# A change to a kernel

A Trainium2 kernel in raw Bass. Each change is traced through the code before it is run; then its result is given, and at the end why.

## The inputs

From the reference program:

~~~python
kernel_name = 'mk_flamingo_gated_d1_seqx_r2_0bf9e9'
~~~

The reference program's inputs, by name, type and shape:

~~~text
x: float32 [16, 256, 1024]
ctx_512: float32 [16, 256, 256]
g_xattn: float32 [1]
g_ffn: float32 [1]
L0_ffn_w_cls: float32 [64, 1024]
L0_ffn_bias: float32 [64]
L0_ffn_w_gate_up: float32 [32, 1024, 1024]
L0_ffn_w_down: float32 [32, 512, 1024]
~~~

## The kernel

This version passes the check below. Parts that the changes do not touch are left out, as marked.

~~~python
from contextlib import ExitStack
import concourse.bass as bass
from concourse import mybir
F32 = mybir.dt.float32
F16 = mybir.dt.float16
I32 = mybir.dt.int32
U32 = mybir.dt.uint32
ALU = mybir.AluOpType
ACT = mybir.ActivationFunctionType
AXX = mybir.AxisListType.X
P = 128
D = 32
G = 4
KV = 8
NH = G * KV
S = 256
T2 = S // P
H = NH * D
KB = H // P
NROUTED = 32
NALL = 64
TOPK = 8
CAP = 512
CT = CAP // P
# ... lines 25 to 29 left out
XS_SCALE = 64.0
C_SCALE = 16.0
W_SCALE = 256.0
A_SCALE = 32.0
# ... lines 34 to 40 stand in the diff
BLOCK_ORDER = (1, 2, 3, 0)
Y_BANK = (4, 0, 2, 4)
FREE = 2
Y_FREE = 8
class Tally:
    def __init__(self, engine, sem, base=0):
        self.engine, self.sem, self.base, self.n = engine, sem, base, 0
    def add(self, instruction):
        instruction.then_inc(self.sem, 1)
        self.n += 1
        return self.base + self.n
    def wait(self, value=None):
        self.engine.wait_ge(self.sem, self.base + self.n if value is None else value)
    def close(self, steps):
        assert self.n == steps, (self.n, steps)
def gated_block_kernel(nc, x, ctx_512, g_xattn, g_ffn, w_cls, bias, w_gate_up, w_down, out, nb=16, ne=NROUTED):
# ... lines 57 to 68 left out
    with ExitStack() as whole:
# ... lines 70 to 72 left out
        def sem(name):
            return whole.enter_context(nc.semaphore(name))
# ... lines 75 to 78 left out
        first = ExitStack()
        stack.append(first)
        x1 = sb("x1", [P, T2, H])
# ... lines 82 to 85 left out
        cx = sb("cx", [P, T2, KV, D])
        kd = sb("kd", [P, T2, KV, 96], F16)
# ... lines 88 to 91 left out
        xn = sb("xn", [P, T2, H])
# ... lines 93 to 98 left out
        x2 = sb("x2", [P, T2, H])
        xs = sb("xs", [P, T2, 2, H], F16)
        xt = sb("xt", [P, 2, T2, KB, P], F16)
        wc = sb("wc", [P, KB, 2, NALL], F16)
        stats = sb("stats", [P, 2, T2, 2, 6])
        mv = sb("mv", [P, 2, T2, 2])
        veps = sb("veps", [P, 2, T2])
        rstd = sb("rstd", [P, 2, T2])
        nmr = sb("nmr", [P, 2, T2])
# ... lines 108 to 119 left out
        token = sb("token", [P, T2, TOPK])
# ... lines 121 to 138 left out
        coef = sb("coef", [P, T2, NROUTED])
        pos = sb("pos", [P, T2, NROUTED])
        place = sb("place", [P, T2, NROUTED])
        carry = sb("carry", [P, NROUTED])
        hot = sb("hot", [P, T2, TOPK, NROUTED])
        pick = sb("pick", [P, 2, T2, TOPK, NROUTED])
        picked = sb("picked", [P, 2, T2 * TOPK])
        dest = sb("dest", [P, 2, T2 * TOPK], I32)
        entry = sb("entry", [P, 2, T2 * TOPK, 2], I32)
# ... lines 148 to 173 left out
        x1_in, cx_in, xr_in = sem("x1_in"), sem("cx_in"), sem("xr_in")
# ... lines 175 to 178 left out
        lists_out = [sem("lists_out0"), sem("lists_out1")]
# ... lines 180 to 189 left out
        pool_order = sem("pool_order")
# ... lines 191 to 199 left out
        khi_ready = sem("khi_ready")
        kd_ready = sem("kd_ready")
        x_full = sem("x_full")
# ... lines 203 to 208 left out
        o_full, o_free = sem("o_full"), sem("o_free")
        x2_ready = sem("x2_ready")
        xhi_ready = sem("xhi_ready")
        xs_ready = sem("xs_ready")
# ... lines 213 to 218 stand in the diff
        gt_full, gt_free = sem("gt_full"), sem("gt_free")
        gu_full = sem("gu_full")
        sg_ready, a32_ready = sem("sg_ready"), sem("a32_ready")
        ahi_ready, alo_ready = sem("ahi_ready"), sem("alo_ready")
        y_full, y_free = sem("y_full"), sem("y_free")
        def on(b, lag):
            return not isinstance(b, int) or 0 <= b + lag < nb
        def at_step(b, n):
            return isinstance(b, int) and b == n
        def fills_of(step):
            lag = {"K": 1, "Q": 2, "M": 1, "X": -2, "L": -2, "C": -2}
# ... lines 230 to 234 left out
        def of_p(b, name):
            return nth_fill(b - 1, name)
# ... lines 237 to 257 left out
        def nth_norm1(b):
            return 2 * b - 2 + (max(0, 3 - b) if isinstance(b, int) else 0)
        def nth_norm2(b):
            return 2 * b + 5 - (max(0, b + 4 - nb) if isinstance(b, int) else 0)
        def loops(eng, step, hinted=None, lead=3):
            for b in range(-2, lead):
                step(b, b % 2)
            trips = (nb - 3 - lead) // 2
            with (nc.Fori(0, trips, engines=[hinted], hint_back_edge=True) if hinted else eng.Fori(0, trips)) as i:
                step(2 * i + lead, 1)
                step(2 * i + lead + 1, 0)
            for b in range(nb - 3, nb + 3):
# ... lines 270 to 275 stand in the diff
            step(0, 0, False)
            with eng.Fori(0, (ne - 4) // 2) as i:
                step(2 * i + 1, 1, False)
# ... lines 279 to 286 left out
        def _(sp):
            sp.dma_start(gates[:, 0:1], g_xattn.rearrange("(a b) -> a b", a=1).to_broadcast([P, 1])).then_inc(small_in, 16)
            sp.dma_start(gates[:, 1:2], g_ffn.rearrange("(a b) -> a b", a=1).to_broadcast([P, 1])).then_inc(small_in, 16)
            sp.dma_start(bias_b[:], bias.rearrange("(a b) -> a b", a=1).to_broadcast([P, NALL])).then_inc(small_in, 16)
# ... lines 291 to 293 left out
            def load_x(b):
                if not is_first(b):
                    sp.wait_ge(xq_ready, 2 * b)
                sp.dma_start(x1[:], x_v[b]).then_inc(x1_in, 16)
            def load_c(b):
                if not is_first(b):
                    sp.wait_ge(kd_ready, b)
                sp.dma_start(cx[:], c_v[b].rearrange("p t (k d) -> p t k d", d=D)).then_inc(cx_in, 16)
            def q_rows(b, par, hf):
                sp.wait_ge(qlo_ready, 4 * b + 2 * hf + 2)
                for c, src in ((0, qh), (1, qh), (2, ql)):
                    for g in range(G):
                        sp.dma_start(qs[32 * c:32 * c + 32, par, head(4 * hf, g):head(4 * hf, g) + 4, :],
                                     src[32 * g:32 * g + 32, hf]).then_inc(q_in[hf], 16)
            def load_v(b, par):
                if not (isinstance(b, int) and b < 2):
                    sp.wait_ge(v_full, 8 * (b - 1))
                for t in range(T2):
                    sp.dma_start(vf[:, par, t, :, 0:D],
                                 c_v[b][:, t].rearrange("p (k d) -> p k d", d=D)).then_inc(v_in, 16)
            def maxima_rows(b, par, hf):
# ... lines 315 to 317 left out
                for part in range(2):
                    sp.dma_start(qs[96 + part:97 + part, par, hs:hs + NH // 2, :],
                                 mrow[16 * part:16 * part + 16, hf, :]).then_inc(mrow_in[hf], 16)
# ... lines 321 to 324 left out
            def store_x2(b):
                sp.wait_ge(x2_ready, b + 1)
                sp.dma_start(o_v[b], x2[:]).then_inc(x2_out, 16)
            def store_pairs(b):
                sp.wait_ge(xs_ready, 2 * b + 2)
                sp.dma_start(pairs_v[b], xs[:].rearrange("p t a h -> p t (a h)")).then_inc(pairs_out, 16)
            def step(b, par):
# ... lines 332 to 351 left out
                if at_step(b, nb - 1):
                    sp.wait_ge(q_in[1], 192 * nb)
                    sp.wait_ge(x_full, of_p(nb - 1, "K1"))
                    for i in range(4):
                        weights(0, i)
                if at_step(b, nb):
                    sp.wait_ge(t_full, 32 * nb)
# ... lines 359 to 381 left out
            for half_out in lists_out:
                sp.wait_ge(half_out, 8 * T2 * TOPK * nb)
            sp.wait_ge(stage1, 4)
            sp.wait_ge(x2_out, 16 * nb)
            sp.wait_ge(pairs_out, 16 * nb)
# ... lines 387 to 410 left out
        def _(pool):
            def const(ins):
                ins.then_inc(pool_order, 1)
                pool_n[0] += 1
                pool.wait_ge(pool_order, pool_n[0])
# ... lines 416 to 440 left out
            n0 = pool_n[0]
            def carry_wait(n):
                pool.wait_ge(pool_order, n0 + n)
                pool.tensor_tensor(spare[:, 2:3], spare[:, 3:4], spare[:, 3:4], ALU.mult).then_inc(pool_order, 1)
            def power(which, n):
                pool.wait_ge(var_ready, n)
                pool.tensor_tensor(rstd[:, which], veps[:, which], half[:], ALU.pow).then_inc(rstd_ready, 1)
            def norm1(b):
                power(0, nth_norm1(b))
            def norm2(b):
                power(1, nth_norm2(b))
            def low_q(b, k):
                taken, n = q_taken(b, f"Q{k}")
                pool.wait_ge(taken, n)
                pool.tensor_tensor(ql[:, k // 2, 2 * (k % 2):2 * (k % 2) + 2], qf[:, k % 2],
# ... lines 456 to 463 stand in the diff
            def scatter(b, par, n0, n1):
                if n0 == 0:
# ... lines 466 to 472 stand in the diff
                        in_=entry[:, par, n, :], in_offset=None, bounds_check=NROUTED * CAP - 1,
# ... lines 474 to 484 stand in the diff
                        norm2(b - 1)
                    if kv == 3 and at_step(b, nb):
# ... lines 487 to 499 stand in the diff
                        low_q(b + 2, 3)
            loops(pool, step, lead=5)
            for half_out in lists_out:
                pool.wait_ge(half_out, 8 * T2 * TOPK * nb)
            pool.memset(slots[:], 0).then_inc(stage1, 1)
            pool.wait_ge(stage1, 4)
            pool.wait_ge(pairs_out, 16 * nb)
            pool.wait_ge(x2_out, 16 * nb)
            pool.wait_ge(xg_clear, 1)
            n0 += carries(nb + 3)
            def gather(e, par):
# ... lines 511 to 513 left out
                carry_wait(e if isinstance(e, int) and e < 2 else (CT + 1) * (e - 2) + 2)
                for c in range(CT):
                    pool.indirect_dma_start(
                        out=xg[:, c].rearrange("p a h -> p (a h)"), out_offset=None, in_=pairs,
                        in_offset=bass.IndirectOffsetOnAxis(ap=gslots[:, par, c, 0:1].bitcast(U32), axis=0),
                        bounds_check=ntok - 1, oob_is_err=False).then_inc(first_in[c] if is_first(e) else gathered, 16)
            def add(e, par, last):
                pool.wait_ge(slots_in[par], 8 * e + 16 if par == 0 else 8 * (e + 1))
                if not is_first(e):
                    pool.wait_ge(added, 16 * CT * e)
                for i, c in enumerate(BLOCK_ORDER):
                    pool.wait_ge(y_free, 8 * e + 2 * (i + 1) + Y_FREE)
                    carry_wait((CT + 1) * e + i + 3 - (max(0, e + 3 - ne) if isinstance(e, int) else 0))
                    pool.indirect_dma_start(
                        out=o_rows, out_offset=bass.IndirectOffsetOnAxis(ap=slots[:, par, c, 0:1].bitcast(U32), axis=0),
                        in_=ys[:, c, :], in_offset=None, bounds_check=ntok - 1, oob_is_err=False,
                        compute_op=ALU.add).then_inc(added, 16)
# ... lines 531 to 539 left out
        def _(act):
            act.wait_ge(small_in, 64)
            act.activation(tgate[:], gates[:], ACT.Tanh).then_inc(setup_act, 1)
            act.activation(wcpair[:, 0, :], wcraw, ACT.Copy, scale=W_SCALE).then_inc(setup_act, 1)
            act.wait_ge(consts, 2)
            def norm_q(b, t):
                if t == 0:
                    act.wait_ge(nmr_ready, nth_norm1(b))
                    if not is_first(b):
# ... lines 549 to 569 stand in the diff
                act.activation(ks[0:96, par, 4 * u:4 * u + 4, :].rearrange("p k s -> p (k s)"), ps_x16[x][0:96, :],
                               ACT.Copy).then_inc(x_free[x], 1)
            def q_stack(b, k):
                act.wait_ge(x_full, of_q(b, f"Q{k}"))
                if k % 2 == 0 and not is_first(b):
                    act.wait_ge(q_in[k // 2], 192 * b)
                if not (is_first(b) and k < 2):
                    act.wait_ge(qlo_ready, 4 * b + k - 1)
                x = x_bank(f"Q{k}", b - 2)
                rows = ps_x[x].rearrange("p (k s) -> p k s", k=2)
                act.activation(qh[:, k // 2, 2 * (k % 2):2 * (k % 2) + 2], rows, ACT.Copy)
                act.activation(qf[:, k % 2], rows, ACT.Copy).then_inc(x_free[x], 1)
            def m_rows(b, hf):
                act.wait_ge(x_full, fill_m(b, hf))
                if not is_first(b):
                    act.wait_ge(mrow_in[hf], 32 * b)
                x = x_bank(f"M{hf}", step_p(b, f"M{hf}"))
                act.activation(mrow[:, hf, :], ps_x16[x][0:32, 0:S], ACT.Copy).then_inc(x_free[x], 1)
            def x_stack(b, u):
                act.wait_ge(x_full, of_r(b, f"X{u}"))
                x = x_bank(f"X{u}", step_r(b, f"X{u}"))
                act.activation(xt[:, u % 2, u // 2].rearrange("p k s -> p (k s)"), ps_x16[x],
                               ACT.Copy).then_inc(x_free[x], 1)
            def router_exp(b):
                act.wait_ge(lneg_ready, b + 1)
                for t in range(T2):
                    act.activation(lexp[:, t], lg[:, t], ACT.Exp, bias=lneg[:, t:t + 1],
                                   scale=1.0 / (XS_SCALE * W_SCALE)).then_inc(lexp_ready, 1)
            def exps(b, kv, tt):
# ... lines 599 to 601 left out
                for pr in range(2):
                    act.wait_ge(t_full, 32 * b + 4 * kv + 2 * tt + pr + 1)
                    act.activation(prob[:, u, 512 * pr:512 * pr + 512], ps_t[:, pr], ACT.Exp,
                                   scale=1.0 / (XS_SCALE * C_SCALE * float(D) ** 0.5)).then_inc(t_free, 1)
            def take_heads(b, kv):
# ... lines 607 to 610 left out
                act.activation(ot[:, kv % 2], ps_v, ACT.Copy).then_inc(v_free, 1)
            def gu_hi(e, j, h):
# ... lines 613 to 616 left out
                act.activation(wgu[:, j % 2, h, 0], wraw[:, j, h * HALF:(h + 1) * HALF], ACT.Copy,
                               scale=W_SCALE).then_inc(wgu_hi, 1)
            def dn_hi(e, n2):
                act.wait_ge(w_in[FB + n2], 32 * (e + 1))
                if not is_first(e):
                    act.wait_ge(y_full, 8 * e)
                act.activation(wdn[:, n2, 0], wraw[:, FB + n2], ACT.Copy, scale=W_SCALE).then_inc(wdn_hi, 1)
            def step(b, par):
                for kv in range(KV):
                    if on(b, 0):
# ... lines 627 to 660 stand in the diff
            act.wait_ge(lexp_ready, 2 * nb)
            act.activation(tgate[:, 0:1], tgate[:, 1:2], ACT.Copy).then_inc(stage1, 1)
            act.wait_ge(stage1, 4)
            act.activation(tgate[:, 0:1], tgate[:, 1:2], ACT.Copy).then_inc(y_free, Y_FREE)
            def silu(e, j):
# ... lines 666 to 668 left out
                act.activation(sg[:, j % 2], ps_gu[:, j % 2, 0], ACT.Silu, scale=1.0 / (XS_SCALE * W_SCALE)).then_inc(sg_ready, 1)
            def act_hi(e, j):
# ... lines 671 to 674 left out
                act.activation(apair[:, 0, j], a32[:, j % 2], ACT.Copy).then_inc(ahi_ready, 1)
            def y_out(e, par, i, n2):
# ... lines 677 to 680 left out
                act.activation(ys[:, c, n2 * 512:(n2 + 1) * 512], psum[:, Y_BANK[i] + n2, :], ACT.Copy,
                               scale=slots[:, par, c, 1:2].bitcast(F32)).then_inc(y_free, 1)
# ... lines 683 to 700 left out
        def _(dve):
            setup = Tally(dve, dve_order)
            def link(ins, tally):
                tally.add(ins)
                tally.wait()
            dve.wait_ge(setup_act, 2)
            dve.tensor_copy(tg_at[:], tgate[:, 0:1]).then_inc(setup_dve, 1)
            dve.tensor_scalar(tg_ff[:], tgate[:, 1:2], ROUTE_SCALE / (A_SCALE * W_SCALE), None, ALU.mult).then_inc(setup_dve, 1)
            dve.scalar_tensor_tensor(out=wcpair[:, 1, :], in0=wcraw, scalar=W_SCALE, in1=wcpair[:, 0, :],
                                     op0=ALU.mult, op1=ALU.subtract).then_inc(setup_dve, 1)
            for u in range(2):
                dve.wait_ge(wc_t, u + 1)
                dve.tensor_copy(wc[:, :, u, :], ps_x16[0][:, 0:KB * NALL].rearrange("p (k e) -> p k e", k=KB)).then_inc(setup_dve, 1)
            dve.wait_ge(consts, 2)
# ... lines 715 to 724 stand in the diff
                    tally.add(dve.bn_aggr(mv[:, which, t], stats[:, which, t]))
                tally.wait()
                scale = XS_SCALE ** -2
                dve.tensor_scalar(veps[:, which], mv[:, which, :, 1], scale, LN_EPS * scale, ALU.mult, ALU.add).then_inc(var_ready, 1)
            def norm_shift(which, n):
# ... lines 730 to 738 stand in the diff
                                         in0=cx[:].rearrange("p t k d -> p (t k) d"), scalar=C_SCALE,
                                         in1=kd[:, :, :, 0:D].rearrange("p t k d -> p (t k) d"),
                                         op0=ALU.mult, op1=ALU.subtract).then_inc(kd_ready, 1)
            def maxima(b, kv, t):
                for pr in range(2):
                    n = 32 * b + 4 * kv + 2 * t + pr
                    dve.wait_ge(s_full, n + 1)
                    if kv % 4 == 0 and t == 0 and pr == 0 and not is_first(b):
# ... lines 747 to 750 left out
            def max_pairs(b, hf, tally):
                dve.wait_ge(s_free, 32 * b + 16 * (hf + 1))
                if not is_first(b):
                    dve.wait_ge(x_full, fill_m(b - 1, hf))
                src = mx[:, :, hf * 16:hf * 16 + 16]
                link(dve.tensor_scalar(mpair[:, hf, :, 0, :], src, -1.0 / M_SCALE, None, ALU.mult), tally)
                dve.scalar_tensor_tensor(out=mpair[:, hf, :, 1, :], in0=src, scalar=-1.0 / M_SCALE,
                                         in1=mpair[:, hf, :, 0, :], op0=ALU.mult, op1=ALU.subtract).then_inc(mpair_ready, 1)
            def heads_out(b, kv, tally):
                dve.wait_ge(o_full, 8 * b + kv + 1)
                link(dve.reciprocal(recip[:], ps_o[:, :, :, D]), tally)
                dve.tensor_tensor(at[:, :, G * kv:G * kv + G, :], ps_o[:, :, :, 0:D],
                                  recip[:].unsqueeze(3).to_broadcast([P, T2, G, D]), ALU.mult).then_inc(o_free, 1)
            def residual(b, tally):
                dve.wait_ge(xr_in, 16 * (b + 1))
                dve.wait_ge(o_free, 8 * (b + 1))
                if not is_first(b):
                    dve.wait_ge(x2_out, 16 * b)
                    dve.wait_ge(xs_ready, 2 * b)
# ... lines 770 to 778 stand in the diff
            def bc(ap, shape):
                return ap.to_broadcast(shape)
            def router_a(b, tally):
                x = x_bank("L", step_r(b, "L"))
                dve.wait_ge(x_full, of_r(b, "L"))
                dve.tensor_reduce(lg[:], ps_x[x][:, 0:2 * T2 * NALL].rearrange("p (t a e) -> p t e a", t=T2, a=2),
                                  AXX, ALU.add).then_inc(x_free[x], 1)
                dve.wait_ge(x_free[x], before("L", step_r(b, "L")) + 1)
                link(dve.tensor_reduce(lmax[:], lg[:], AXX, ALU.max), tally)
                dve.tensor_scalar(lneg[:], lmax[:], -1.0 / (XS_SCALE * W_SCALE), None, ALU.mult).then_inc(lneg_ready, 1)
            def router_b(b, tally):
                dve.wait_ge(lexp_ready, 2 * b + 2)
                link(dve.tensor_reduce(lsum[:], lexp[:], AXX, ALU.add), tally)
                link(dve.reciprocal(lrec[:], lsum[:]), tally)
                link(dve.tensor_tensor(score[:], lexp[:], bc(lrec[:].unsqueeze(2), [P, T2, NALL]), ALU.mult), tally)
                link(dve.tensor_tensor(biased[:], score[:], bc(bias_b[:].unsqueeze(1), [P, T2, NALL]), ALU.add), tally)
# ... lines 795 to 800 stand in the diff
                    tally.add(dve.max_index(topi[:, t], top[:, t], biased[:, t]))
                    tally.add(dve.match_replace(left[:, t], top[:, t], biased[:, t], -1e30))
                tally.wait()
                dve.tensor_tensor(mask[:], left[:], biased[:], ALU.not_equal).then_inc(mask_ready, 1)
                tally.add(dve.tensor_copy(topf[:], topi[:]))
            def router_w(b, tally):
                dve.wait_ge(mask_ready, b + 1)
                tally.wait()
                link(dve.tensor_tensor(wsel[:], score[:], mask[:], ALU.mult), tally)
                tally.add(dve.tensor_reduce(wsum[:, :, 0], wsel[:], AXX, ALU.add))
                tally.add(dve.tensor_reduce(wzero[:, :, 0], wsel[:, :, NROUTED:], AXX, ALU.add))
                tally.add(dve.tensor_tensor(hot[:].rearrange("p t k e -> p (t k) e"),
                                            bc(iota_e[:].unsqueeze(1), [P, T2 * TOPK, NROUTED]),
                                            bc(topf[:].rearrange("p t k -> p (t k)").unsqueeze(2), [P, T2 * TOPK, NROUTED]),
                                            ALU.is_equal))
                tally.wait()
                link(dve.tensor_scalar(wsum[:], wsum[:], ROUTE_EPS, None, ALU.add), tally)
                link(dve.reciprocal(wrec[:], wsum[:]), tally)
                link(dve.tensor_tensor(wzero[:], wzero[:], wrec[:], ALU.mult), tally)
                link(dve.tensor_scalar(wzero[:], wzero[:], ROUTE_SCALE, 1.0, ALU.mult, ALU.add), tally)
                link(dve.scalar_tensor_tensor(out=wfac[:, :, 0], in0=wzero[:, :, 0], scalar=tg_ff[:], in1=wrec[:, :, 0],
                                              op0=ALU.mult, op1=ALU.mult), tally)
                link(dve.tensor_tensor(coef[:], wsel[:, :, 0:NROUTED], bc(wfac[:], [P, T2, NROUTED]), ALU.mult), tally)
            def positions(b, tally):
                x = x_bank("C", step_r(b, "C"))
                dve.wait_ge(x_full, of_r(b, "C"))
# ... lines 827 to 837 stand in the diff
            def entries_b(b, par, tally):
                tally.wait()
                link(dve.tensor_reduce(picked[:], pick[:].rearrange("p w t k e -> p w (t k) e"), AXX, ALU.add), tally)
                if not (isinstance(b, int) and b < 2):
                    dve.wait_ge(lists_out[par], 8 * T2 * TOPK * (b - par))
                tally.add(dve.tensor_scalar(dest[:, par], picked[:, 0], NO_SLOT, None, ALU.add))
                tally.add(dve.tensor_copy(entry[:, par, :, 1].bitcast(F32), picked[:, 1]))
# ... lines 845 to 854 stand in the diff
                return orders(3) + own(3) * (b - 3)
            def gu_lo(e, j, h):
                dve.wait_ge(wgu_hi, 2 * FB * e + 2 * j + h + 1)
                dve.scalar_tensor_tensor(out=wgu[:, j % 2, h, 1], in0=wraw[:, j, h * HALF:(h + 1) * HALF], scalar=W_SCALE,
                                         in1=wgu[:, j % 2, h, 0], op0=ALU.mult, op1=ALU.subtract).then_inc(wgu_lo, 1)
            def dn_lo(e, n2):
                dve.wait_ge(wdn_hi, 2 * e + n2 + 1)
                dve.scalar_tensor_tensor(out=wdn[:, n2, 1], in0=wraw[:, FB + n2], scalar=W_SCALE, in1=wdn[:, n2, 0],
                                         op0=ALU.mult, op1=ALU.subtract).then_inc(wdn_lo, 1)
            def step(b, par):
                tally = Tally(dve, dve_order, orders(b))
                def scored(kv, t):
                    if kv == 0 and on(b, 0):
                        maxima(b, KV - 1, t)
                    if kv > 0 and on(b, 1):
# ... lines 870 to 887 stand in the diff
                    if kv >= 3 and on(b, 0):
# ... lines 889 to 912 stand in the diff
                        dve.wait_ge(v_full, 8 * nb)
                        dve.memset(xg[:], 0.0).then_inc(xg_clear, 1)
                tally.close(own(b))
            loops(dve, step, mybir.EngineType.DVE)
            dve.wait_ge(x_free[x_bank("C", nb + 1)], before("C", nb + 1) + 1)
# ... lines 918 to 922 left out
            def take_t(e, u):
                c, part = u // 2, u % 2
# ... lines 925 to 927 left out
            def gate_up(e, j):
# ... lines 929 to 933 left out
                dve.scalar_tensor_tensor(out=a32[:, j % 2], in0=ps_gu[:, j % 2, 1],
                                         scalar=A_SCALE / (XS_SCALE * W_SCALE), in1=sg[:, j % 2],
                                         op0=ALU.mult, op1=ALU.mult).then_inc(a32_ready, 1)
# ... lines 937 to 959 left out
        def _(pe):
# ... lines 961 to 975 left out
            def k_transpose(b, u):
                pe.wait_ge(kd_ready, b + 1)
                px = take_bank(f"K{u}", b - 1)
                for k in range(4):
                    for t in range(T2):
                        mm = pe.transpose(px[0:96, k * S + t * P:k * S + (t + 1) * P], kd[:, t, 4 * u + k, 0:96], ident[:])
                mm.then_inc(x_full, 1)
            def q_transpose(b, k):
# ... lines 984 to 991 left out
                mm.then_inc(x_full, 1)
            def m_transpose(b, hf):
# ... lines 994 to 997 left out
                mm.then_inc(x_full, 1)
# ... lines 999 to 1047 left out
            def x_transpose(b, u):
# ... lines 1049 to 1053 left out
                mm.then_inc(x_full, 1)
            def logits(b):
# ... lines 1056 to 1065 left out
                mm.then_inc(x_full, 1)
            def counts(b):
# ... lines 1068 to 1076 left out
                pe.matmul(px[:, 2 * n:3 * n], ones[:], m1, start=False, stop=True).then_inc(x_full, 1)
            def step(b, par):
# ... lines 1079 to 1085 left out
                        values(b - 1, 1 - par, kv + KV - 2, u)
                    if kv >= 2 and on(b, 0):
                        values(b, par, kv - 2, u)
                for kv in range(KV):
# ... lines 1090 to 1097 stand in the diff
                    if on(b, 0):
                        scores_t(b, par, kv, 1)
                    scored(kv, 1)
                    if kv < 3 and on(b, -1):
                        o_transpose(b - 1, kv + KV - 3)
                    if kv >= 3 and on(b, 0):
                        o_transpose(b, kv - 3)
                    valued(kv, 1)
                    if kv == 1 and on(b, 0):
# ... lines 1107 to 1112 stand in the diff
                        m_transpose(b + 1, 0)
                    if kv == 6 and on(b, -2):
                        counts(b - 2)
                    if kv == 7 and on(b, 2):
# ... lines 1117 to 1120 left out
            pe.wait_ge(x_free[x_bank("C", nb + 1)], before("C", nb + 1) + 1)
            pe.transpose(ps_x16[1][0:32, 0:P], ident[:, 0:32], ident[:]).then_inc(stage1, 1)
            def t_rows(e, u, skipped=0):
                c, part = u // 2, u % 2
# ... lines 1125 to 1244 left out
~~~

## The check

Each version is built for the chip and then run in the instruction-level simulator with its race detector on. The run must end, and the outputs must be finite and agree with the reference within bounds. A version can fail by a data race, a semaphore race, a deadlock, NaN or inf, wrong values, a read of memory that it has not written, or a refusal by the build. The simulator fills memory that was never written with NaN and refuses most reads of bytes that still belong to an earlier tile. The race detector takes semaphore waits and drains, with what follows from them, as order. Queue order serves between TensorE's matmuls and transposes, except in the row-tile case below; on another engine it does not order a compute instruction's write after an earlier compute instruction's read, whatever the distance. It also counts as data races, when nothing orders them, two engines on one PSUM bank and 32-partition quadrant, reads included; two matmuls from different row tiles of one tiling mode into one bank and quadrant; and two Pool instructions in which different Q7 cores both read or both write the same 16 partitions, the cores being counted from each operand's start partition. A wait on an engine's compute instruction covers its earlier compute instructions. Most reads of SBUF or PSUM bytes last written under another tensor's name are refused, padding included.

## Change 1, to the kernel above

~~~diff
--- before.py
+++ after.py
@@ -34,7 +34,7 @@
 M_SCALE = 32768.0
 VW = 2 * D
 NO_SLOT = float(1 << 20)
-FILLS = ["K0", "X1", "M1", "X2", "X3", "K1", "Q0", "L", "Q1", "M0", "Q2", "C", "Q3", "X0"]
+FILLS = ["K0", "X1", "K1", "M1", "X2", "X3", "Q0", "L", "Q1", "M0", "Q2", "C", "Q3", "X0"]
 Q_SLOT = {3: 0, 4: 1, 6: 2}
 CHUNKS = FB + 2
 HALF = 1024
@@ -213,6 +213,7 @@
         lneg_ready, lexp_ready = sem("lneg_ready"), sem("lexp_ready")
         mask_ready = sem("mask_ready")
         entry_ready = sem("entry_ready")
+        list_ready = sem("list_ready")
         stage1 = sem("stage1")
         wgu_hi, wgu_lo = sem("wgu_hi"), sem("wgu_lo")
         wdn_hi, wdn_lo = sem("wdn_hi"), sem("wdn_lo")
@@ -270,6 +271,8 @@
                 step(b, b % 2)
         def early(b):
             return isinstance(b, int) and b >= nb
+        def on_pool(b):
+            return not (isinstance(b, int) and b >= nb - 3)
         def is_first(b):
             return isinstance(b, int) and b == 0
         def loops2(eng, step):
@@ -456,8 +459,35 @@
                                    qh[:, k // 2, 2 * (k % 2):2 * (k % 2) + 2], ALU.subtract).then_inc(qlo_ready, 1)
             def carries(b):
                 if isinstance(b, int):
-                    return sum(on(i, -3) + (4 * on(i, -3) + 3 * on(i, -4)) * (not early(i)) for i in range(-2, b))
-                return carries(5) + 8 * (b - 5)
+                    return sum(on(i, -3) + (4 * on(i, -3) + 3 * on(i, -4) + N_LIST * on(i, -3)) * (not early(i))
+                               for i in range(-2, b))
+                return carries(5) + (8 + N_LIST) * (b - 5)
+            N_LIST = 10
+            def lists_of(b, par, part):
+                first = carries(b + 3) + (3 if on(b, -1) else 0) - (0 if part == 2 or not on(b, -1) else 2 - part)
+                n = [n0 + first + (0, 2, 7)[part]]
+                def link(ins):
+                    ins.then_inc(pool_order, 1)
+                    n[0] += 1
+                    pool.wait_ge(pool_order, n[0])
+                sums = pick[:].rearrange("p w t k e -> p (w t k) e")
+                picked_t = picked[:].rearrange("p w n -> p (w n)").unsqueeze(2)
+                if part == 0:
+                    pool.wait_ge(list_ready, b + 1)
+                    for w, src in ((0, place), (1, coef)):
+                        link(pool.tensor_tensor(pick[:, w], hot[:], src[:].unsqueeze(2).to_broadcast([P, T2, TOPK, NROUTED]),
+                                                ALU.mult))
+                elif part == 1:
+                    for half_e in (16, 8, 4, 2):
+                        link(pool.tensor_tensor(sums[:, :, 0:half_e], sums[:, :, 0:half_e], sums[:, :, half_e:2 * half_e], ALU.add))
+                    link(pool.tensor_tensor(picked_t, sums[:, :, 0:1], sums[:, :, 1:2], ALU.add))
+                else:
+                    if not (isinstance(b, int) and b < 2):
+                        pool.wait_ge(lists_out[par], 8 * T2 * TOPK * (b - par))
+                    link(pool.tensor_scalar(dest[:, par], picked[:, 0], NO_SLOT, None, ALU.add))
+                    link(pool.tensor_copy(entry[:, par, :, 1].bitcast(F32), picked[:, 1]))
+                    link(pool.tensor_copy(entry[:, par, :, 0], token[:].rearrange("p t k -> p (t k)")))
+                    pool.tensor_scalar(token[:], token[:], float(S), None, ALU.add).then_inc(entry_ready, 1)
             def paced(b, kv, n):
                 pool.wait_ge(v_full, 8 * b + kv - 2)
                 carry_wait(carries(b) + n)
@@ -466,7 +496,7 @@
                     if is_first(b):
                         pool.wait_ge(lists_set, 16)
                     pool.wait_ge(entry_ready, b + 1)
-                    carry_wait(carries(b + 3) + 3 * (on(b, -1) and not early(b + 3 if isinstance(b, int) else b)))
+                    carry_wait(carries(b + 3) + (3 * on(b, -1) + N_LIST) * on_pool(b))
                 for n in range(n0, min(n1, T2 * TOPK)):
                     pool.indirect_dma_start(
                         out=lists, out_offset=bass.IndirectOffsetOnAxis(ap=dest[:, par, n:n + 1].bitcast(U32), axis=0),
@@ -474,11 +504,17 @@
                         oob_is_err=False).then_inc(lists_out[par], 16)
             def step(b, par):
                 for kv in range(KV):
-                    if kv == 0 and on(b, 2):
+                    if kv < 3 and on(b, -4) and not early(b):
+                        if kv == 1 and on(b, 2):
+                            norm1(b + 2)
+                        paced(b, kv, kv + (0, 0, 3)[kv] + (0, 0, 0)[kv])
+                        scatter(b - 4, par, 10 + 2 * kv, 12 + 2 * kv)
+                    elif kv == 1 and on(b, 2):
                         norm1(b + 2)
-                    if kv < 3 and on(b, -4) and not early(b):
-                        paced(b, kv, kv)
-                        scatter(b - 4, par, 10 + 2 * kv, 12 + 2 * kv)
+                    if on(b, -3) and not early(b) and kv in (1, 2, 3):
+                        lists_of(b - 3, 1 - par, kv - 1)
+                    if kv == 4 and on(b, -1) and not early(b):
+                        norm2(b - 1)
                     if kv == 2 and at_step(b, nb):
                         scatter(b - 3, 1 - par, 0, 10)
                     if kv == 3 and on(b, -1) and early(b):
@@ -487,13 +523,11 @@
                         scatter(b - 3, 1 - par, 10, T2 * TOPK)
                     elif kv >= 3 and on(b, -3) and not at_step(b, nb):
                         if kv > 3 and not early(b):
-                            paced(b, kv, kv if on(b, -4) else kv - 3)
+                            paced(b, kv, kv + N_LIST if on(b, -4) else kv - 3 + N_LIST)
                         if at_step(b, nb - 1) or early(b):
                             scatter(b - 3, 1 - par, 3 * kv - 9, 3 * kv - 6 if kv < KV - 1 else T2 * TOPK)
                         else:
                             scatter(b - 3, 1 - par, 2 * kv - 6, 2 * kv - 4)
-                    if kv == 3 and on(b, -1) and not early(b):
-                        norm2(b - 1)
                     if kv in Q_SLOT and on(b, 2):
                         low_q(b + 2, Q_SLOT[kv])
                     if kv == 7 and on(b, 2):
@@ -549,21 +583,21 @@
                         act.wait_ge(x_full, of_q(b - 1, "Q3"))
                 act.activation(xq[:, t], x1[:, t], ACT.Identity, scale=rstd[:, 0, t:t + 1],
                                bias=nmr[:, 0, t:t + 1]).then_inc(xq_ready, 1)
-            def hi_k(b):
-                act.wait_ge(cx_in, 16 * (b + 1))
-                if not is_first(b):
-                    act.wait_ge(x_full, of_p(b - 1, "K1"))
-                for c in (0, 2):
-                    act.activation(kd[:, :, :, c * D:(c + 1) * D], cx[:], ACT.Copy, scale=C_SCALE).then_inc(khi_ready, 1)
-            def hi_x(b, t):
-                if t == 0:
+            def hi_k(b, c):
+                if c == 0:
+                    act.wait_ge(cx_in, 16 * (b + 1))
+                    if not is_first(b):
+                        act.wait_ge(x_full, of_p(b - 1, "K1"))
+                act.activation(kd[:, :, :, c * D:(c + 1) * D], cx[:], ACT.Copy, scale=C_SCALE).then_inc(khi_ready, 1)
+            def hi_x(b, t, c):
+                if t == 0 and c == 0:
                     act.wait_ge(nmr_ready, nth_norm2(b))
                     if not is_first(b):
                         act.wait_ge(x_full, of_r(b - 1, "X3"))
                         act.wait_ge(pairs_out, 16 * b)
-                for to in (xs[:, t, 0, :], xn[:, t]):
-                    act.activation(to, x2[:, t], ACT.Identity, scale=rstd[:, 1, t:t + 1],
-                                   bias=nmr[:, 1, t:t + 1]).then_inc(xhi_ready, 1)
+                to = xn[:, t] if c else xs[:, t, 0, :]
+                act.activation(to, x2[:, t], ACT.Identity, scale=rstd[:, 1, t:t + 1],
+                               bias=nmr[:, 1, t:t + 1]).then_inc(xhi_ready, 1)
             def k_stack(b, par, u):
                 act.wait_ge(x_full, of_p(b, f"K{u}"))
                 x = x_bank(f"K{u}", b - 1)
@@ -627,34 +661,49 @@
                         exps(b, kv, 0)
                     if kv == 0 and on(b, -2):
                         x_stack(b - 2, 0)
-                    if kv in (0, 3) and on(b, 1):
-                        k_stack(b + 1, 1 - par, kv // 3)
-                    if kv in Q_SLOT and on(b, 2):
-                        q_stack(b + 2, Q_SLOT[kv])
+                    if kv in (0, 1) and on(b, 1):
+                        k_stack(b + 1, 1 - par, kv)
+                    if kv == 2 and on(b, 2):
+                        norm_q(b + 2, 0)
+                    if kv == 3 and on(b, -2):
+                        x_stack(b - 2, 3)
+                    if kv == 4 and on(b, 2):
+                        hi_k(b + 2, 0)
+                        q_stack(b + 2, 1)
                     if kv == 5 and on(b, -1):
-                        hi_x(b - 1, 0)
+                        hi_x(b - 1, 0, 0)
+                    if kv == 5 and on(b, 2):
+                        hi_k(b + 2, 2)
+                    if kv == 6 and on(b, 1):
+                        m_rows(b + 1, 0)
+                    if kv == 6 and on(b, 2):
+                        q_stack(b + 2, 2)
+                    if kv == 7 and on(b, -1):
+                        hi_x(b - 1, 1, 1)
                     if on(b, 0):
                         exps(b, kv, 1)
                     if kv < 2 and on(b, -1):
                         take_heads(b - 1, kv + KV - 2)
                     if kv >= 2 and on(b, 0):
                         take_heads(b, kv - 2)
+                    if kv == 0 and on(b, -2):
+                        x_stack(b - 2, 1)
+                    if kv == 1 and on(b, 0):
+                        m_rows(b, 1)
+                    if kv == 1 and on(b, -2):
+                        x_stack(b - 2, 2)
+                    if kv == 2 and on(b, 2):
+                        norm_q(b + 2, 1)
+                    if kv == 3 and on(b, 2):
+                        q_stack(b + 2, 0)
+                    if kv == 4 and on(b, -2):
+                        router_exp(b - 2)
+                    if kv == 5 and on(b, -1):
+                        hi_x(b - 1, 0, 1)
+                    if kv == 6 and on(b, -1):
+                        hi_x(b - 1, 1, 0)
                     if kv == 7 and on(b, 2):
                         q_stack(b + 2, 3)
-                    if kv in (1, 2) and on(b, 2):
-                        norm_q(b + 2, kv - 1)
-                    if kv == 1 and on(b, 0):
-                        m_rows(b, 1)
-                    if kv < 3 and on(b, -2):
-                        x_stack(b - 2, kv + 1)
-                    if kv == 4 and on(b, -2):
-                        router_exp(b - 2)
-                    if kv == 5 and on(b, 1):
-                        m_rows(b + 1, 0)
-                    if kv == 5 and on(b, -1):
-                        hi_x(b - 1, 1)
-                    if kv == 3 and on(b, 2):
-                        hi_k(b + 2)
                     if kv >= 4 and at_step(b, nb + 2):
                         gu_hi(0, (kv - 4) // 2, kv % 2)
             loops(act, step, mybir.EngineType.Activation)
@@ -715,10 +764,10 @@
             dve.wait_ge(setup_dve, 5)
             def carry_wait(tally):
                 tally.add(dve.memset(spare[:, 0:1], 0.0))
-            def norm_stats(src, which, tally):
-                for t in range(T2):
-                    for c in range(2):
-                        tally.add(dve.bn_stats(stats[:, which, t, c], src[:, t, 512 * c:512 * c + 512]))
+            def norm_stats(src, which, t, tally):
+                for c in range(2):
+                    tally.add(dve.bn_stats(stats[:, which, t, c], src[:, t, 512 * c:512 * c + 512]))
+            def norm_var(which, tally):
                 tally.wait()
                 carry_wait(tally)
                 for t in range(T2):
@@ -730,9 +779,9 @@
                 dve.wait_ge(rstd_ready, n)
                 dve.scalar_tensor_tensor(out=nmr[:, which], in0=mv[:, which, :, 0], scalar=-1.0, in1=rstd[:, which],
                                          op0=ALU.mult, op1=ALU.mult).then_inc(nmr_ready, 1)
-            def stats_q(b, tally):
+            def stats_q(b, t, tally):
                 dve.wait_ge(x1_in, 16 * (b + 1))
-                norm_stats(x1, 0, tally)
+                norm_stats(x1, 0, t, tally)
             def low_k(b):
                 dve.wait_ge(khi_ready, 2 * b + 2)
                 dve.scalar_tensor_tensor(out=kd[:, :, :, D:2 * D].rearrange("p t k d -> p (t k) d"),
@@ -770,9 +819,9 @@
                 dve.scalar_tensor_tensor(out=x2[:].rearrange("p t h -> p (t h)"), in0=at[:].rearrange("p t h d -> p (t h d)"),
                                          scalar=tg_at[:], in1=xr[:].rearrange("p t h -> p (t h)"),
                                          op0=ALU.mult, op1=ALU.add).then_inc(x2_ready, 1)
-            def stats_x(b, tally):
+            def stats_x(b, t, tally):
                 dve.wait_ge(x2_ready, b + 1)
-                norm_stats(x2, 1, tally)
+                norm_stats(x2, 1, t, tally)
             def low_x(b, t):
                 dve.wait_ge(xhi_ready, 4 * b + 2 * t + 2)
                 dve.tensor_tensor(xs[:, t, 1], xn[:, t], xs[:, t, 0], ALU.subtract).then_inc(xs_ready, 1)
@@ -795,6 +844,10 @@
                 carry_wait(tally)
                 for t in range(T2):
                     tally.add(dve.max(top[:, t], biased[:, t]))
+                tally.wait()
+            def router_i(b, tally):
+                if not is_first(b):
+                    dve.wait_ge(entry_ready, b)
                 tally.wait()
                 carry_wait(tally)
                 for t in range(T2):
@@ -827,11 +880,16 @@
                 px = ps_x[x][:, 0:3 * NROUTED].rearrange("p (t e) -> p t e", t=3)
                 link(dve.tensor_tensor(pos[:], px[:, 0:2], bc(carry[:].unsqueeze(1), [P, T2, NROUTED]), ALU.add), tally)
                 dve.tensor_tensor(carry[:], px[:, 2], carry[:], ALU.add).then_inc(x_free[x], 1)
-            def entries_a(b, tally):
                 tally.wait()
                 link(dve.tensor_tensor(place[:], pos[:], bc(slot0[:].unsqueeze(1), [P, T2, NROUTED]), ALU.add), tally)
-                link(dve.scalar_tensor_tensor(out=place[:], in0=pos[:], scalar=float(CAP), in1=place[:],
-                                              op0=ALU.is_lt, op1=ALU.mult), tally)
+                dve.scalar_tensor_tensor(out=place[:], in0=pos[:], scalar=float(CAP), in1=place[:],
+                                         op0=ALU.is_lt, op1=ALU.mult).then_inc(list_ready, 1)
+            def entries_a(b, tally):
+                dve.wait_ge(list_ready, b + 1)
+                if not on_pool(b - 1):
+                    tally.wait()
+                else:
+                    dve.wait_ge(entry_ready, b)
                 for w, src in ((0, place), (1, coef)):
                     for t in range(T2):
                         tally.add(dve.tensor_tensor(pick[:, w, t], hot[:, t], bc(src[:, t].unsqueeze(1), [P, TOPK, NROUTED]), ALU.mult))
@@ -845,10 +903,10 @@
                 link(dve.tensor_copy(entry[:, par, :, 0], token[:].rearrange("p t k -> p (t k)")), tally)
                 dve.tensor_scalar(token[:], token[:], float(S), None, ALU.add).then_inc(entry_ready, 1)
                 dve.wait_ge(entry_ready, b + 1)
-            N_A, N_PAIRS, N_OUT, N_R1, N_R2, N_R3 = 7, 1, 1, 7, 25, 10
+            N_A, N_PAIRS, N_OUT, N_R1, N_R2, N_R3 = 7, 1, 1, 7, 26, 8
             def own(b):
                 return (N_A * on(b, 2) + N_PAIRS * (on(b, 0) + on(b, 1)) + N_OUT * (3 * on(b, -1) + 5 * on(b, 0))
-                        + N_R1 * on(b, -1) + N_R2 * on(b, -2) + N_R3 * on(b, -3))
+                        + N_R1 * on(b, -1) + N_R2 * on(b, -2) + N_R3 * (on(b, -3) and early(b)))
             def orders(b):
                 if isinstance(b, int):
                     return sum(own(i) for i in range(-2, b))
@@ -870,18 +928,24 @@
                         maxima(b + 1, kv - 1, t)
                 for kv in range(KV):
                     scored(kv, 0)
-                    if kv == 0 and on(b, 2):
-                        stats_q(b + 2, tally)
+                    if kv == 0 and early(b) and on(b, -3):
+                        entries_a(b - 3, tally)
+                        entries_b(b - 3, 1 - par, tally)
+                    if kv < 2 and on(b, 2):
+                        stats_q(b + 2, kv, tally)
                     if kv == 1 and on(b, 2):
-                        norm_shift(0, nth_norm1(b + 2))
-                    if kv == (0 if early(b) else 1) and on(b, -3):
-                        entries_a(b - 3, tally)
+                        norm_var(0, tally)
                     if kv == 3 and on(b, -1):
-                        stats_x(b - 1, tally)
+                        stats_x(b - 1, 0, tally)
                     if kv == 4 and on(b, -1):
-                        norm_shift(1, nth_norm2(b - 1))
-                    if kv == 6 and on(b, -1):
-                        low_x(b - 1, 0)
+                        norm_var(1, tally)
+                    if kv == 4 and on(b, -2):
+                        router_a(b - 2, tally)
+                    if kv == 6 and on(b, -2):
+                        router_i(b - 2, tally)
+                    if kv == 7 and on(b, -2):
+                        router_w(b - 2, tally)
+                        positions(b - 2, tally)
                     scored(kv, 1)
                     if kv < 3 and on(b, -1):
                         heads_out(b - 1, kv + KV - 3, tally)
@@ -889,24 +953,22 @@
                         heads_out(b, kv - 3, tally)
                     if kv == 0 and on(b, 0):
                         max_pairs(b, 1, tally)
-                    if kv == (0 if early(b) else 2) and on(b, -3):
-                        entries_b(b - 3, 1 - par, tally)
+                    if kv == 1 and on(b, 2):
+                        norm_shift(0, nth_norm1(b + 2))
                     if kv == 2 and on(b, -1):
                         residual(b - 1, tally)
-                    if kv == 3 and on(b, -2):
-                        router_a(b - 2, tally)
+                    if kv == 3 and on(b, -1):
+                        stats_x(b - 1, 1, tally)
                     if kv == 4 and on(b, 1):
                         max_pairs(b + 1, 0, tally)
-                    if kv == 4 and on(b, 2):
+                    if kv == 4 and on(b, -1):
+                        norm_shift(1, nth_norm2(b - 1))
+                    if kv == 5 and on(b, 2):
                         low_k(b + 2)
                     if kv == 5 and on(b, -2):
                         router_b(b - 2, tally)
-                    if kv == 6 and on(b, -1):
-                        low_x(b - 1, 1)
-                    if kv == 6 and on(b, -2):
-                        positions(b - 2, tally)
-                    if kv == 7 and on(b, -2):
-                        router_w(b - 2, tally)
+                    if kv >= 6 and on(b, -1):
+                        low_x(b - 1, kv - 6)
                     if kv >= 4 and at_step(b, nb + 2):
                         gu_lo(0, (kv - 4) // 2, kv % 2)
                     if kv == 0 and at_step(b, nb + 1):
@@ -1090,8 +1152,8 @@
                     if on(b, 0):
                         scores_t(b, par, kv, 0)
                     scored(kv, 0)
-                    if kv in (0, 3) and on(b, 1):
-                        k_transpose(b + 1, kv // 3)
+                    if kv == 0 and on(b, 1):
+                        k_transpose(b + 1, 0)
                     if kv in Q_SLOT and on(b, 2):
                         q_transpose(b + 2, Q_SLOT[kv])
                     valued(kv, 0)
@@ -1107,6 +1169,8 @@
                         m_transpose(b, 1)
                     if kv in (0, 1, 2) and on(b, -2):
                         x_transpose(b - 2, kv + 1)
+                    if kv == 0 and on(b, 1):
+                        k_transpose(b + 1, 1)
                     if kv == 3 and on(b, -2):
                         logits(b - 2)
                     if kv == 5 and on(b, 1):
~~~

### Trace

1. The diff, hunk by hunk.
 - `FILLS`: "K1" moves ahead of "M1" (order of the X banks, `x_full`, `x_free`).
 - New semaphore `list_ready` and new helper `on_pool`.
 - Pool: `carries` gains `N_LIST`=10; new `lists_of` works on `pick`, `picked`, `dest`, `entry`, `token` and increments `pool_order` and `entry_ready`.
 - Pool `scatter` and `step`: new `carry_wait` and `paced` counts; `norm1` and `norm2` move.
 - ACT: `hi_k` and `hi_x` are split into single activations; the step schedule is reordered.
 - DVE: `norm_stats` is split into per-`t` stats and `norm_var`; `router_i` is split out with an `entry_ready` wait; `positions` takes over the `place` arithmetic; `entries_a` gets new waits; `N_R2`=26, `N_R3`=8; the step is reordered.
 - PE: `k_transpose(b + 1, 1)` moves from kv 3 to the second half of kv 0.

2. Fill order. PE at kv 0 issues K0, then X1 (`x_transpose(b - 2, kv + 1)`), then K1; at kv 1 M1 then X2; at kv 2 X3. That is the new list order. ACT drains K0 and X1 at kv 0, K1 then M1 then X2 at kv 1, X3 and Q0 at kv 3, Q1 at kv 4, M0 and Q2 at kv 6, Q3 at kv 7. DVE drains L at kv 4 and C at kv 7. Each is drained after it is issued. The body of `take_bank` is not printed; nothing visible contradicts the order.

3. DVE tallies. `stats_q` 2+2 and `norm_var` 1+2 give `N_A`=7; `stats_x` gives `N_R1`=7 likewise. For R2: `router_a` 1, `router_b` 4+1+2=7, `router_i` 1+4+1=6, `router_w` 1+3+6=10, `positions` 2, together 26. For R3: `entries_a` 4, `entries_b` 4, together 8, counted only when `early(b)`. The symbolic `own(3)` has `early` false, as the loop body needs. `tally.close(own(b))` holds.

4. Do Pool's reads of `hot`, `coef` and `place` have a closed hand-over? `list_ready` is raised by the last `place` instruction, after the linked `coef`, and Pool waits `pool.wait_ge(list_ready, b + 1)`. For overwriting, `router_i` holds `dve.wait_ge(entry_ready, b)` before the next `hot`, `coef` and `place`. The last Pool list is nb-4; DVE's first, nb-3, waits `entry_ready` >= nb-3, so increments by the two engines do not mix. This closes.

5. ACT splits. `hi_k(b + 2, 0)` keeps its wait for `cx_in` and K1; c=2 follows on the same queue. `low_k` waits `khi_ready` 2b+2, both halves. `hi_x` keeps its waits at t=0, c=0, and `low_x` waits 4b+2t+2, which matches the issue order xs0, xn0, xs1, xn1. These close.

6. `pool_order` at step 3, the first with `on(b, -3)`, and without `on(b, -4)`. Every increment comes from Pool itself: `const`, `carry_wait` and `link`. `carries(3)`=0; counts below are above `n0`.
 - kv 1: part 0 has two links, starting from `(0, 2, 7)[0]`=0; count 2.
 - kv 2: part 1 has five links, starting from 2; count 7.
 - kv 3: part 2 has three links, starting from 7; count 10. The last `token` instruction raises `entry_ready` only.
 - kv 3 `scatter` at n0=0: `carry_wait(0 + (0 + 10) * 1)` waits 10, met; count 11.
 - kv 4 to 7: `paced(b, kv, kv - 3 + N_LIST)` waits 11, 12, 13, 14; count 15.
 `carries(4)` = 1 + 4 + 10 = 15, which agrees.

7. Step 4, the first with `on(4, -4)`. The call is `paced(b, kv, kv + (0, 0, 3)[kv] + (0, 0, 0)[kv])`, and `paced` runs `carry_wait(carries(b) + n)`, which waits `n0 + carries(b) + n` before its own incrementing instruction.
 - kv 0: n=0, waits 15; met; count 16. No list part runs, since parts sit at `kv in (1, 2, 3)`.
 - kv 1: n=1, waits 16; met; count 17.
 - kv 1: `lists_of(1, ..., 0)`. `first` = 15 + 3 - 2 = 16, so its two links wait 17 and 18 while the count rises to 18 and then 19. These waits lag by one, but cannot block. The two instructions write different halves of `pick`.
 - kv 2: `paced` comes before `lists_of` part 1. n = 2 + 3 = 5, so it waits 15 + 5 = 20. The count is at most 19.
 Could another engine supply the missing increment? The printed increments of `pool_order` are all Pool's own, and the next one in Pool's program is the instruction behind this very wait.

8. Is the 19 right? Issued in step 4 before the wait: `paced` at kv 0 (1), `paced` at kv 1 (1), two part-0 links (2), so 15 + 4 = 19. `power` raises `rstd_ready`, `low_q` raises `qlo_ready`, and scatters raise `lists_out`; none raises `pool_order`. `n0 = pool_n[0]` is taken after the constants, and step 6 shows the count exact relative to it. Lines 416 to 440 are left out, but a larger real count would need an increment that bypasses `pool_n`. The wait for 20 stays unmet.

9. What stops with Pool? `norm2(3)` at kv 4 of step 4 is never issued, so `rstd_ready` stays short and DVE halts in `norm_shift(1, ...)`; ACT's `hi_x` waits on `nmr_ready`, and the rest follows. The lagging start in part 1 (15 + 3 - 1 + 2 = 19 against a true 20) would leave its dependent adds one increment short of ordered, a race, but part 1 of list 1 lies behind the blocked wait. In step 3, part 1's starts are exact, so its halving adds are properly chained.

10. Remaining operands. The Pool additions are SBUF-only `tensor_tensor`, `tensor_scalar` and `tensor_copy`; the Trainium skill's GPSIMD page rules out PSUM there, and none is touched. `pick` is written by part 0 before part 1 reads it, `picked` by part 1 before part 2.

11. Forecast. Everything up to step 3 is counted exactly. At step 4, kv 2, Pool waits for a value of its own semaphore that only later Pool instructions can reach, on every schedule. The possible race in part 1 comes after it. A hang is expected.

Verdict before the run: it deadlocks (chance of passing: 3 in 100).

### Result

The version deadlocked.

~~~text
DeadlockException: Deadlock detected!
simulate(): machine quiescent with 11 timeline(s) still parked — deadlock:
  Core 0: PL waits for an instruction of its own.
  The program has branches, so an instruction said to be still to come may never run.
  Core 0: PL is stuck at I-1028 (TensorTensor, kernel.py:447): pool_order (Sem132) is 33 and must be >= 34. PL I-1028 (TensorTensor, kernel.py:447) would add 1, but PL is stuck at it; 136 more instructions would add to it.
  Core 0: SP is stuck at I-413 (DMACopy, kernel.py:309): qlo_ready (Sem142) is 24 and must be >= 26. PL I-1062 (TensorTensor, kernel.py:458) would add 1, but comes 20 instructions after I-1028, where PL is stuck; 15 more instructions would add to it.
  Core 0: PE is stuck at I-9221 (Matmult, kernel.py:1072): s_free (Sem149) is 176 and must be >= 177. DVE I-4940 (TensorReduce, kernel.py:798) adds 1 on each pass of its loop, and DVE is stuck in that loop at I-5564; 131 more instructions would add to it.
  Core 0: DVE is stuck at I-5564 (TensorScalarPtr, kernel.py:780): rstd_ready (Sem137) is 10 and must be >= 11. PL I-1064 (TensorTensor, kernel.py:450) would add 1, but comes 2
~~~

## Trying a fix

Step 7 found it. With 14 constants as `n0`, its 19 and 20 are the message's 33 and 34 on `pool_order`, at line 447. At kv 2 `paced` needs n = 4. `lists_of` parts 0 and 1 each start one low; they need 2 and 5, so `1 - part`.

~~~diff
--- before.py
+++ after.py
@@ -465,5 +465,5 @@
             N_LIST = 10
             def lists_of(b, par, part):
-                first = carries(b + 3) + (3 if on(b, -1) else 0) - (0 if part == 2 or not on(b, -1) else 2 - part)
+                first = carries(b + 3) + (3 if on(b, -1) else 0) - (0 if part == 2 or not on(b, -1) else 1 - part)
                 n = [n0 + first + (0, 2, 7)[part]]
                 def link(ins):
@@ -508,5 +508,5 @@
                         if kv == 1 and on(b, 2):
                             norm1(b + 2)
-                        paced(b, kv, kv + (0, 0, 3)[kv] + (0, 0, 0)[kv])
+                        paced(b, kv, kv + (0, 0, 2)[kv])
                         scatter(b - 4, par, 10 + 2 * kv, 12 + 2 * kv)
                     elif kv == 1 and on(b, 2):
~~~

From `carries(b)` the steady step now waits 0 and 1 in `paced`, 3 and 4 in part 0, 4 in `paced`, 6 to 10 in part 1, 11 to 13 in part 2, 13 in `scatter`, then 14 to 17, ending at 18 as `carries` says. Every link is exact, so the halving adds are ordered. The remaining risk is a fault hidden later, in the reordered X banks or the hand-over of lists near `nb`; the printed counts there agree. Chance of passing: 84 in 100.

The patched version passed the check.

The run confirms both edits together; it ran neither alone, and no chip ran the patched version. The patch cures the hang and makes the links of parts 0 and 1 wait for their true counts. It gives up no part of the change; the two multiplies of part 0, which write different halves of `pick`, are now fully chained as well. "With 14 constants as `n0`" is a guess at left-out lines, read back from the message.

## Why change 1 failed

The rule comes from the code: a wait on a semaphore that only its own engine raises must be reachable by increments issued before it. Before the change Pool raised `pool_order` once per kv there, so `paced(b, kv, kv)` was exact, and the list arithmetic was chained on DVE. The Trainium skill's page on debugging hangs lists unsatisfiable semaphore waits as a cause, so a chip would hang too (not run).

The trace in hindsight. The forecast was right, and by the real cause. Step 7 decided it, and it holds. Step 8 rested on left-out lines for `n0` being exact; the gap of one in the message settles that. Step 9's halt of DVE in `norm_shift(1, ...)` agrees with the message's line on `rstd_ready`. The second fault of step 9, part 1 starting one short, was not reached because the hang comes first. The patched version does not have it: there part 1 starts at 15 + 3 + 2 = 20, the true count.

To carry over. When counted instructions are interleaved with others on one engine's self-counted semaphore, recount each wait from the increments issued before it, at the first step where both streams run together.
